# A change to a kernel

A Trainium2 kernel in raw Bass. Each change is traced through the code before it is run; then its result is given, and at the end why.

## The inputs

From the reference program:

~~~python
kernel_name = 'mk_conv_preact_d2_conv_nchw256_c097e9'
~~~

The reference program's inputs, by name, type and shape:

~~~text
x: float32 [4, 256, 64, 64]
L0_conv_cfc: float32 [256, 2]
L0_conv_theta_w: float32 [128, 256]
L0_conv_theta_b: float32 [128]
L0_conv_phi_w: float32 [128, 256]
L0_conv_phi_b: float32 [128]
L0_conv_g_w: float32 [128, 256]
L0_conv_g_b: float32 [128]
L0_conv_out_w: float32 [256, 128]
L0_conv_out_b: float32 [256]
L1_conv_w_qkv: float32 [768, 256]
L1_conv_w_out: float32 [256, 256]
L1_conv_b_out: float32 [256]
L1_conv_g: float32 [256]
~~~

## The kernel

This version passes the check below. Parts that the changes do not touch are left out, as marked.

~~~python
from contextlib import ExitStack
import concourse.bass as bass
from concourse import mybir
ALU = mybir.AluOpType
ACT = mybir.ActivationFunctionType
F32 = mybir.dt.float32
F32R = mybir.dt.float32r
AX = mybir.AxisListType
P = 128
N, C, L = 4, 256, 4096
KT = C // P
CH = C // 2
CK = 512
NCK = L // CK
QT = CK // P
NQ = 4
QW = L // NQ
JQ = QW // P
JT = L // P
GROUPS = 32
GC = C // GROUPS
EPS_GN = 1e-5
EPS_STD = 1e-5
EPS_LN = 1e-5
HEADS, DH = 8, 32
C_CFC0, C_CFC1, C_THB, C_PHB, C_GB, C_OUTB, C_BOUT, C_LNG = 0, 2, 4, 5, 6, 7, 9, 11
N_PAR = 13
def nonlocal_block(nc, x, par, wth, wph, wg, wout, x1):
    ctx = ExitStack()
    with ctx:
        def sb(name, shape, dt=F32):
            return ctx.enter_context(nc.sbuf_tensor(name, shape, dt))
        def sem(name):
            return ctx.enter_context(nc.semaphore(name))
# ... lines 35 to 57 left out
        tick = sb("tick", [P, 3])
        bst = sb("bst", [P, KT, NCK, 6])
        mv = sb("mv", [P, KT, 2])
# ... lines 61 to 68 left out
        psA = ctx.enter_context(nc.psum_tensor("psA", [P, 2, 2 * CK], F32))
        psT = ctx.enter_context(nc.psum_tensor("psT", [P, 3, CK], F32))
        psO = ctx.enter_context(nc.psum_tensor("psO", [P, CK], F32))
        w_loaded = sem("w_loaded")
        x_loaded = sem("x_loaded")
# ... lines 74 to 79 left out
        step = sem("step")
# ... lines 81 to 105 left out
        A_IMG = NCK + NCK * QT * NQ
        def a_idx(n, b, t, c):
            return n * A_IMG + NCK + b * (QT * NQ) + t * NQ + c
        T_STAGE = JT + 1 + KT + 1
        T_IMG = 2 + NCK * T_STAGE - 2
        T_INV, T_OUT, T_TH = JT, JT + 1, JT + 1 + KT
        assert T_STAGE % 3 == 0 and T_IMG % 3 == 0
        def t_base(n, b):
            late = 1 if isinstance(b, int) and b == NCK - 1 else 0
            return n * T_IMG + 2 + b * T_STAGE - late
        def t_slot(e, k):
            return (2 + k - e) % 3
        def cell(par, t, q):
            return probs[:, (t * NQ + q) if par == 0 else (q * NQ + t), :]
# ... lines 120 to 123 left out
        def _(sp):
            for dst, src in ((wth_s[:], wth.rearrange("(k p) o -> p k o", p=P)),
                             (wph_s[:], wph.rearrange("(k p) o -> p k o", p=P)),
                             (wg_s[:], wg.rearrange("(k p) o -> p k o", p=P)),
                             (wout_s[:], wout[:, :]), (pr[:], par[:, :])):
                sp.dma_start(dst, src).then_inc(w_loaded, 16)
            def stage(n, b, has_th):
                sp.wait_ge(res_free, 16 * (n * NCK + b + 1))
                sp.dma_start(res[:], x_v[n, :, :, bass.ds(b * CK, CK)]).then_inc(res_loaded, 16)
                if has_th:
                    sp.wait_ge(t_ready, n * T_IMG + b * T_STAGE + 2)
                    sp.dma_start(sq[:], x_v[n, :, :, bass.ds((b + 2) * CK, CK)]).then_inc(sq_loaded, 16)
                sp.wait_ge(t_used, t_base(n, b) + T_TH)
                sp.dma_start(x1_v[n, :, :, bass.ds(b * CK, CK)], res[:]).then_inc(res_free, 16)
            with sp.Fori(0, N) as n:
                for k in range(KT):
                    sp.dma_start(xs[:, k, :], x_v[n, :, k, :]).then_inc(x_loaded, 16)
                sp.dma_start(sq[:], x_v[n, :, :, 0:CK]).then_inc(sq_loaded, 16)
                sp.wait_ge(t_ready, n * T_IMG + 1)
                sp.dma_start(sq[:], x_v[n, :, :, CK:2 * CK]).then_inc(sq_loaded, 16)
                with sp.Fori(0, (NCK - 2) // 2) as pair:
                    for e in range(2):
                        stage(n, pair * 2 + e, True)
                stage(n, NCK - 2, False)
                stage(n, NCK - 1, False)
            sp.wait_ge(res_free, 16 * (N * NCK + 1))
        @block.gpsimd
        def _(pool):
            pool.memset(ident[:], 0.0).then_inc(const_step, 1)
            pool.memset(ones[:], 1.0).then_inc(consts, 1)
            pool.memset(tick[:], 0.0).then_inc(res_free, 16)
            pool.memset(grp[:], 1.0 / GC).then_inc(const_step, 1)
            pool.wait_ge(const_step, 2)
            pool.affine_select(out=ident[:], in_=ident[:], compare_op=ALU.not_equal, fill=1.0, base=0,
                               pattern=[[-1, P]], channel_multiplier=1).then_inc(consts, 1)
            gv = grp[:].rearrange("p (a c) -> p a c", c=GC)
            pool.affine_select(out=gv, in_=gv, compare_op=ALU.is_ge, fill=0.0, base=0,
                               pattern=[[-GC, P // GC], [0, GC]], channel_multiplier=1).then_inc(const_step, 1)
            pool.wait_ge(const_step, 3)
            pool.affine_select(out=gv, in_=gv, compare_op=ALU.is_ge, fill=0.0, base=GC - 1,
                               pattern=[[GC, P // GC], [0, GC]], channel_multiplier=-1).then_inc(consts, 1)
            def carry(i):
                pool.tensor_tensor(tick[:, i:i + 1], ab[:, 0, 0:1], ab[:, 0, 0:1], ALU.add)
            def s_block(n, b):
                pool.wait_ge(sq_loaded, 16 * (n * NCK + b + 1))
                carry(0)
                for k in range(KT):
                    ins = pool.tensor_scalar(sq[:, k, :], sq[:, k, :], ab[:, 0, k:k + 1], ab[:, 1, k:k + 1],
                                             ALU.mult, ALU.add)
                ins.then_inc(sq_ready, 1)
            def stage(n, b, has_th):
                pool.wait_ge(res_loaded, 16 * (n * NCK + b + 1))
                carry(2)
                for k in range(KT):
                    ins = pool.tensor_scalar(res[:, k, :], res[:, k, :], ab[:, 2, k:k + 1], ab[:, 1, k:k + 1],
                                             ALU.mult, ALU.add)
                ins.then_inc(res_ready, 1)
                if has_th:
                    s_block(n, b + 2)
            with pool.Fori(0, N) as n:
                pool.wait_ge(ab_ready, n + 1)
                s_block(n, 0)
                s_block(n, 1)
                with pool.Fori(0, (NCK - 2) // 2) as pair:
                    for e in range(2):
                        stage(n, pair * 2 + e, True)
                stage(n, NCK - 2, False)
                stage(n, NCK - 1, False)
# ... lines 192 to 195 left out
            def three_pass(out, lh, ll, rh, rl, start, stop):
                pe.matmul(out, lh, rh, start=start, stop=False)
                pe.matmul(out, ll, rh, start=False, stop=False)
                return pe.matmul(out, lh, rl, start=False, stop=stop)
            def theta(n, b, idx, slot):
                pe.wait_ge(sq_ready, n * NCK + b + 1)
                if idx is not None:
                    pe.wait_ge(t_used, idx - 2)
                for k in range(KT):
                    ins = pe.matmul(psT[:, slot, :], wth_s[:, k, :], sq[:, k, :], start=(k == 0), stop=(k == KT - 1))
                ins.then_inc(t_ready, 1)
            def scores(n, b, t, c):
                pe.wait_ge(a_used, a_idx(n, b, t, c) - 1)
                for h in range(2):
                    cols = slice(c * QW + h * CK, c * QW + (h + 1) * CK)
                    q = slice(t * P, (t + 1) * P)
                    ins = three_pass(psA[:, c % 2, h * CK:(h + 1) * CK], th_h[:, q], th_l[:, q],
                                     phi_h[:, cols], phi_l[:, cols], True, True)
                ins.then_inc(scored, 1)
            def turn(n, b, e, par, j):
                base = t_base(n, b)
                if j % JQ == 0:
                    pe.wait_ge(exped, (n * NCK + b + 1) * QT * NQ - NQ + j // JQ + 1)
                pe.wait_ge(t_used, base + max(j - 2, -1))
                for t in range(QT):
                    ins = pe.transpose(psT[:, t_slot(e, j), t * P:(t + 1) * P],
                                       cell(par, t, j // JQ)[:, (j % JQ) * P:(j % JQ + 1) * P], ident[:])
                ins.then_inc(t_ready, 1)
            def weigh(n, b, j):
                pe.wait_ge(t_used, t_base(n, b) + j + 1)
                s = j % 4
                ins = three_pass(psO[:, :], gT_h[:, j, :], gT_l[:, j, :], pT_h[:, s, :], pT_l[:, s, :],
                                 j == 0, j == JT - 1)
                if j == JT - 1:
                    ins.then_inc(pv_done, 1)
# ... lines 231 to 298 left out
            def exp(n, b, par, t, c):
                if c == 0:
                    act.wait_ge(negmax, (n * NCK + b) * QT + t + 1)
                act.activation(cell(par, t, c), cell(par, t, c), ACT.Exp, bias=nm[:, t:t + 1],
                               accum_out=den[:, par, t, c:c + 1]).then_inc(exped, 1)
            def theta_h(n, idx, slot):
                act.wait_ge(t_ready, idx + 1)
                act.activation(th_h[:], psT[:, slot, :], ACT.Identity,
                               bias=pr[:, C_THB:C_THB + 1]).then_inc(thh_ready, 1)
            def prob_h(n, b, e, j):
                act.wait_ge(t_ready, t_base(n, b) + j + 1)
                act.activation(pT_h[:, j % 4, :], psT[:, t_slot(e, j), :], ACT.Copy).then_inc(pTh_ready, 1)
# ... lines 311 to 367 left out
        def _(dve):
            def evac(n, b, par, t, c):
                dve.wait_ge(scored, (n * NCK + b) * QT * NQ + t * NQ + c + 1)
                dve.tensor_scalar(cell(par, t, c), psA[:, c % 2, :], 1.0, None, ALU.mult, ALU.max,
                                  accum_out=mx[:, t, c:c + 1]).then_inc(a_used, 1)
            def neg_max(n, b, t):
                dve.wait_ge(a_used, a_idx(n, b, t, NQ))
                dve.tensor_reduce(nm[:, t:t + 1], mx[:, t, :], AX.X, ALU.max, negate=True).then_inc(negmax, 1)
            def low(out, ps, bias, high):
                if bias is None:
                    return dve.tensor_tensor(out, ps, high.bitcast(F32), ALU.subtract)
                return dve.scalar_tensor_tensor(out=out, in0=ps, scalar=bias, in1=high.bitcast(F32),
                                                op0=ALU.add, op1=ALU.subtract)
            def theta_l(n, b, slot):
                dve.wait_ge(thh_ready, n * NCK + b + 1)
                low(th_l[:], psT[:, slot, :], pr[:, C_THB:C_THB + 1], th_h[:]).then_inc(t_used, 1)
            def prob_l(n, b, e, j):
                dve.wait_ge(pTh_ready, (n * NCK + b) * JT + j + 1)
                low(pT_l[:, j % 4, :], psT[:, t_slot(e, j), :], None, pT_h[:, j % 4, :]).then_inc(t_used, 1)
            def inverse_sums(n, b, par):
                dve.wait_ge(exped, (n * NCK + b + 1) * QT * NQ)
                dve.tensor_reduce(dsum[:, 0, :], den[:, par, :, :], AX.X, ALU.add).then_inc(sums, 1)
                dve.wait_ge(sums, (n * NCK + b) * 2 + 1)
                dve.reciprocal(dsum[:, 1, :], dsum[:, 0, :]).then_inc(sums, 1)
                dve.wait_ge(sums, (n * NCK + b) * 2 + 2)
                for t in range(QT):
                    ins = dve.tensor_scalar(dg[:, t, :], ident[:], dsum[:, 1, t:t + 1], None, ALU.mult)
                ins.then_inc(dg_ready, 1)
            def stage(n, b, e, par, has_a, has_th):
# ... lines 397 to 411 left out
                dve.wait_ge(rb_ready, n * NCK + b + 1)
                dve.tensor_tensor(o_n[:], psO[:], rb[:], ALU.mult).then_inc(t_used, 1)
                if has_a:
                    for c in range(1, NQ):
# ... lines 416 to 418 left out
                for k in range(KT):
                    dve.wait_ge(t_ready, t_base(n, b) + T_OUT + k + 1)
                    dve.scalar_tensor_tensor(out=res[:, k, :], in0=psT[:, t_slot(e, T_OUT + k), :],
                                             scalar=pr[:, C_OUTB + k:C_OUTB + k + 1], in1=res[:, k, :],
                                             op0=ALU.add, op1=ALU.add).then_inc(t_used, 1)
                if has_th:
                    theta_l(n, b + 2, t_slot(e, T_TH))
            dve.wait_ge(consts, 3)
            dve.wait_ge(w_loaded, 80)
            with dve.Fori(0, N) as n:
                count = [0]
                def link(ins, wait=True):
                    count[0] += 1
                    ins.then_inc(step, 1)
                    if wait:
                        dve.wait_ge(step, n * STEPS + count[0])
                tt, ts_ = dve.tensor_tensor, dve.tensor_scalar
                dve.wait_ge(x_loaded, 32 * (n + 1))
                for k in range(KT):
                    for c in range(NCK):
# ... lines 439 to 476 left out
                def s_chunk(c):
                    cols = slice(c * CK, (c + 1) * CK)
                    ts_(xs[:, 1, cols], xs[:, 1, cols], ab[:, 0, 1:2], ab[:, 1, 1:2],
                        ALU.mult, ALU.add).then_inc(s1_ready, 1)
                s_chunk(0)
                s_chunk(1)
# ... lines 483 to 506 left out
def linear_attention_block(nc, x1, par, wqkv, wout, y):
    ctx = ExitStack()
    with ctx:
        def sb(name, shape, dt=F32):
            return ctx.enter_context(nc.sbuf_tensor("l1_" + name, shape, dt))
        def sem(name):
            return ctx.enter_context(nc.semaphore("l1_" + name))
        xb = sb("xb", [P, 2, KT, L])
# ... lines 515 to 531 left out
        ident = sb("ident", [P, P])
        omean = sb("omean", [P, P])
        grp = sb("grp", [P, P])
        tick = sb("tick", [P, 1])
        bst = sb("bst", [P, KT, NCK, 6])
        mv = sb("mv", [P, KT, 2])
        me = sb("me", [P, 2, KT])
# ... lines 539 to 541 left out
        epsc = sb("epsc", [P, 1])
# ... lines 543 to 547 left out
        room = vT[:].rearrange("p j c -> p (j c)")
        sqr = room[:, 0:4 * CK].rearrange("p (a o c) -> p a o c", a=2, o=KT)
        zb = room[:, 4 * CK:8 * CK].rearrange("p (a o c) -> p a o c", a=2, o=KT)
        ssq = room[:, 8 * CK:10 * CK].rearrange("p (a c) -> p a c", a=2)
        std = room[:, 10 * CK:12 * CK].rearrange("p (a c) -> p a c", a=2)
        rstd = room[:, 12 * CK:13 * CK]
        ps = ctx.enter_context(nc.psum_tensor("l1_ps", [P, 8, CK], F32))
        w_loaded = sem("w_loaded")
        x_loaded = [sem("x_loaded0"), sem("x_loaded1")]
        y_stored = sem("y_stored")
# ... lines 558 to 560 left out
        wl_ready = sem("wl_ready")
        b_mean = sem("b_mean")
        bc_ready = sem("bc_ready")
        step = sem("step")
        root = sem("root")
        gp_done = sem("gp_done")
        t_normed = sem("t_normed")
# ... lines 568 to 586 left out
        m_step = sem("m_step")
        m_mm = sem("m_mm")
        y_mm = sem("y_mm")
        sq_ready = sem("sq_ready")
        ss_ready = sem("ss_ready")
        var_mm = sem("var_mm")
        std_ready = sem("std_ready")
        rstd_ready = sem("rstd_ready")
        z_ready = sem("z_ready")
        y_ready = sem("y_ready")
        NP = NCK * 2
        NS = NCK * KT
        x1_v = x1.rearrange("n (k p) l -> n p k l", p=P)
        y_v = y.rearrange("n (k p) l -> n p k l", p=P)
        def chunk(c):
            return bass.ds(c * CK, CK)
        block = ctx.enter_context(nc.Block())
        @block.sync
        def _(sp):
            for dst, src in ((wf, wqkv.rearrange("(k p) o -> p k o", p=P)),
                             (wo[:], wout.rearrange("(k p) o -> p k o", p=P)), (pr[:], par[:, :])):
                sp.dma_start(dst, src).then_inc(w_loaded, 16)
            for n in range(2):
                for k in range(KT):
                    sp.dma_start(xb[:, n, k, :], x1_v[n, :, k, :]).then_inc(x_loaded[n], 16)
            for n in range(2, N):
                sp.wait_ge(y_stored, 16 * NCK * (n - 1))
                for k in range(KT):
                    sp.dma_start(xb[:, n % 2, k, :], x1_v[n, :, k, :]).then_inc(x_loaded[n % 2], 16)
            sp.wait_ge(y_stored, 16 * NCK * N)
        @block.gpsimd
        def _(pool):
            pool.memset(ident[:], 0.0).then_inc(const_step, 1)
            pool.memset(grp[:], 1.0 / GC).then_inc(const_step, 1)
            pool.memset(omean[:], 1.0 / C).then_inc(consts, 1)
            pool.memset(epsc[:], EPS_LN).then_inc(consts, 1)
            pool.memset(cm[:], 0.0).then_inc(consts, 1)
            pool.wait_ge(const_step, 2)
            pool.affine_select(out=ident[:], in_=ident[:], compare_op=ALU.not_equal, fill=1.0, base=0,
                               pattern=[[-1, P]], channel_multiplier=1).then_inc(consts, 1)
            gv = grp[:].rearrange("p (a c) -> p a c", c=GC)
            pool.affine_select(out=gv, in_=gv, compare_op=ALU.is_ge, fill=0.0, base=0,
                               pattern=[[-GC, P // GC], [0, GC]], channel_multiplier=1).then_inc(const_step, 1)
            pool.wait_ge(const_step, 3)
            pool.affine_select(out=gv, in_=gv, compare_op=ALU.is_ge, fill=0.0, base=GC - 1,
                               pattern=[[GC, P // GC], [0, GC]], channel_multiplier=-1).then_inc(consts, 1)
            def t_low(n, c, buf):
                pool.wait_ge(th_ready, n * NCK + c + 1)
                pool.tensor_tensor(t_l[:, buf, :, :], tf[:], t_h[:, buf, :, :].bitcast(F32),
                                   ALU.subtract).then_inc(tl_ready, 1)
            def q_norm(n, c, h):
                pool.wait_ge(q_inv, n * NP + c * 2 + h + 1)
                v = qs[:, h, :, :].rearrange("p t (a d) -> p (t a) d", d=DH)
                pool.tensor_tensor(v, v, rq[:, h, 2, :].unsqueeze(2).to_broadcast([P, 2 * HEADS, DH]),
                                   ALU.mult).then_inc(q_normed, 1)
            def chunk_qkv(n, c, buf, more):
                q_norm(n, c, 0)
                if more:
                    t_low(n, c + 1, 1 - buf)
                q_norm(n, c, 1)
            with pool.Fori(0, N) as n:
                t_low(n, 0, 0)
                with pool.Fori(0, NCK // 2 - 1) as pair:
                    for e in range(2):
                        chunk_qkv(n, pair * 2 + e, e, True)
                chunk_qkv(n, NCK - 2, 0, True)
                chunk_qkv(n, NCK - 1, 1, False)
                with pool.Fori(0, NCK // 2) as pair:
                    for e in range(2):
                        pool.wait_ge(sq_ready, n * NCK + pair * 2 + e + 1)
                        pool.tensor_tensor(ssq[:, e, :], sqr[:, e, 0, :], sqr[:, e, 1, :],
                                           ALU.add).then_inc(ss_ready, 1)
        @block.tensor
        def _(pe):
# ... lines 661 to 666 left out
            pe.wait_ge(wh_ready, KT)
            pe.wait_ge(wl_ready, KT)
            def qv(n, c, buf, h, first):
                if not first:
                    pe.wait_ge(v_copied, n * NP + c * 2 + h - 1)
                for t in range(2):
                    at = slice((2 * h + t) * P, (2 * h + t + 1) * P)
                    for k in range(KT):
                        for i, (a, b) in enumerate(((t_h, wh), (t_l, wh), (t_h, wl))):
                            ins = pe.matmul(ps[:, 2 * h + t, :], a[:, buf, k, at], b[:, k, 0:2 * C],
                                            start=(k == 0 and i == 0), stop=(k == KT - 1 and i == 2))
                ins.then_inc(qv_mm, 1)
            def k_proj(n, c, buf, o, first):
                if not first:
                    pe.wait_ge(k_copied, n * NS + c * KT + o - 1)
                w = slice((4 + o) * P, (5 + o) * P)
                for k in range(KT):
                    for i, (a, b) in enumerate(((wh, t_h), (wl, t_h), (wh, t_l))):
                        ins = pe.matmul(ps[:, 4 + o, :], a[:, k, w], b[:, buf, k, :],
                                        start=(k == 0 and i == 0), stop=(k == KT - 1 and i == 2))
                ins.then_inc(k_mm, 1)
            def q_turn(n, c, h, first):
                pe.wait_ge(q_normed, n * NP + c * 2 + h + 1)
                if not first:
                    pe.wait_ge(q_copied, n * NP + c * 2 + h - 1)
                for o in range(KT):
                    for t in range(2):
                        ins = pe.transpose(ps[:, 6 + h, (2 * o + t) * P:(2 * o + t + 1) * P],
                                           qs[:, h, t, o * P:(o + 1) * P], ident[:])
                ins.then_inc(q_turned, 1)
            def chunk_qkv(n, c, buf, first, second=False):
                pe.wait_ge(tl_ready, n * NCK + c + 1)
                pe.wait_ge(th_ready, n * NCK + c + 1)
                qv(n, c, buf, 0, first)
                if not first:
                    q_turn(n, c - 1, 1, second)
                k_proj(n, c, buf, 0, first)
                qv(n, c, buf, 1, first)
                q_turn(n, c, 0, first)
                k_proj(n, c, buf, 1, first)
            def k_turn(n, c, o, first):
                pe.wait_ge(k_exped, n * NS + c * KT + o + 1)
                if not first:
                    pe.wait_ge(kT_ready, n * NS + c * KT + o - 1)
                for t in range(QT):
                    ins = pe.transpose(ps[:, 4 + o, t * P:(t + 1) * P], ke[:, o, t * P:(t + 1) * P], ident[:])
                ins.then_inc(k_turned, 1)
            def context(n, c, o, start, stop):
                pe.wait_ge(kT_ready, n * NS + c * KT + o + 1)
                for t in range(QT):
                    ins = pe.matmul(ps[:, 6 + o, 0:P], kT[:, o, t * P:(t + 1) * P],
                                    vT[:, c * QT + t, o * P:(o + 1) * P],
                                    start=(start and t == 0), stop=(stop and t == QT - 1),
                                    skip_group_check=True)
                ins.then_inc(ctx_mm, 1)
            def y_prod(n, c, par, first):
                if not first:
                    pe.wait_ge(z_ready, n * NCK + c - 1)
                for o in range(KT):
                    for g in range(KT):
                        ins = pe.matmul(ps[:, 2 * par + o, :], mTc[:, g, o * P:(o + 1) * P], q[:, g, chunk(c)],
                                        start=(g == 0), stop=(g == KT - 1))
                ins.then_inc(y_mm, 1)
            def var(n, c, par):
                pe.wait_ge(ss_ready, n * NCK + c + 1)
                pe.matmul(ps[:, 4 + par, :], omean[:], ssq[:, par, :], start=True, stop=True).then_inc(var_mm, 1)
            with pe.Fori(0, N) as n:
                pe.wait_ge(step, n * G_STEPS + 4)
                pe.matmul(ps[:, 6, 0:2 * KT], grp[:], me[:].rearrange("p a k -> p (a k)"),
                          start=True, stop=True).then_inc(gp_done, 1)
                chunk_qkv(n, 0, 0, True)
                chunk_qkv(n, 1, 1, False, True)
                with pe.Fori(1, NCK // 2) as pair:
                    for e in range(2):
# ... lines 741 to 753 left out
                for o in range(KT):
                    context(n, NCK - 1, o, False, True)
                pe.wait_ge(m_step, n * M_STEPS + 3)
                for g in range(KT):
                    ins = pe.transpose(ps[:, 0, g * P:(g + 1) * P], cm[:, g, :], ident[:])
                ins.then_inc(m_mm, 1)
                pe.wait_ge(m_step, n * M_STEPS + 4)
                for g in range(KT):
                    ins = pe.matmul(ps[:, 1, g * C:(g + 1) * C], cT[:, g, :], wo[:, g, :], start=True, stop=True)
                ins.then_inc(m_mm, 1)
                pe.wait_ge(m_step, (n + 1) * M_STEPS)
                y_prod(n, 0, 0, True)
                y_prod(n, 1, 1, True)
                var(n, 0, 0)
# ... lines 768 to 773 left out
        def _(act):
# ... lines 775 to 779 left out
            act.wait_ge(consts, 5)
            def t_high(n, c, buf):
                act.wait_ge(t_normed, n * NCK + c + 1)
                act.activation(t_h[:, buf, :, :], tf[:], ACT.Copy).then_inc(th_ready, 1)
            def q_exp(n, c, h):
                act.wait_ge(q_shifted, n * NP + c * 2 + h + 1)
                act.activation(qs[:, h, :, :], qs[:, h, :, :], ACT.Exp).then_inc(q_exped, 1)
            def v_copy(n, c, h):
                act.activation(vT[:, bass.ds(c * QT + 2 * h, 2), :], ps[:, 2 * h:2 * h + 2, C:2 * C],
                               ACT.Copy).then_inc(v_copied, 1)
            def q_copy(n, c, h):
                act.wait_ge(q_turned, n * NP + c * 2 + h + 1)
                act.activation(q[:, :, bass.ds(c * CK + h * 2 * P, 2 * P)],
                               ps[:, 6 + h, :].rearrange("p (o t) -> p o t", o=KT), ACT.Copy).then_inc(q_copied, 1)
            def chunk_qkv(n, c, buf, first, more):
                q_exp(n, c, 0)
                v_copy(n, c, 0)
                if more:
                    t_high(n, c + 1, 1 - buf)
                if not first:
                    q_copy(n, c - 1, 1)
                q_exp(n, c, 1)
                v_copy(n, c, 1)
                q_copy(n, c, 0)
            def k_exp(n, c, o, first):
                if not first:
                    act.wait_ge(k_turned, n * NS + c * KT + o - 1)
                act.activation(ke[:, o, :], kraw[:, o, chunk(c)], ACT.Exp, bias=kcol[:, 0, o:o + 1],
                               accum_out=kst[:, o, 1, bass.ds(c, 1)]).then_inc(k_exped, 1)
            def square(n, c, par):
                act.wait_ge(y_mm, n * NCK + c + 1)
                for o in range(KT):
                    ins = act.activation(sqr[:, par, o, :], ps[:, 2 * par + o, :], ACT.Square, bias=bc[:, o:o + 1])
                ins.then_inc(sq_ready, 1)
            def deviation(n, c, par):
                act.wait_ge(var_mm, n * NCK + c + 1)
                act.activation(std[:, par, :], ps[:, 4 + par, :], ACT.Sqrt, bias=epsc[:, 0:1]).then_inc(std_ready, 1)
            def store(n, c):
                act.wait_ge(y_ready, n * NCK + c + 1)
                act.dma_start(y_v[n, :, :, chunk(c)], xb[:, n % 2, :, chunk(c)]).then_inc(y_stored, 16)
            act.wait_ge(bc_ready, 2)
            with act.Fori(0, N) as n:
                act.wait_ge(step, n * G_STEPS + G_ROOT)
                act.activation(sm[:, 4, :], sm[:, 3, :], ACT.Sqrt).then_inc(root, 1)
                t_high(n, 0, 0)
                chunk_qkv(n, 0, 0, True, True)
                chunk_qkv(n, 1, 1, False, True)
                with act.Fori(1, NCK // 2 - 1) as pair:
                    for e in range(2):
# ... lines 829 to 835 left out
                with act.Fori(1, NCK) as c:
                    for o in range(KT):
                        k_exp(n, c, o, False)
                square(n, 0, 0)
                square(n, 1, 1)
                deviation(n, 0, 0)
                with act.Fori(1, NCK // 2) as pair:
                    for e in range(2):
                        square(n, pair * 2 + e, e)
                        deviation(n, pair * 2 + e - 1, 1 - e)
                        store(n, pair * 2 + e - 2)
                deviation(n, NCK - 1, 1)
                store(n, NCK - 2)
                store(n, NCK - 1)
                act.wait_ge(y_stored, 16 * NCK * (n + 1))
        @block.vector
        def _(dve):
            dve.wait_ge(w_loaded, 48)
            dve.wait_ge(consts, 5)
            dve.wait_ge(b_mean, 1)
            dve.tensor_copy(msum[:, 0, 0:1], ps[:, 0, 0:1]).then_inc(bc_ready, 1)
            dve.wait_ge(bc_ready, 1)
            dve.tensor_scalar(bc[:], pr[:, C_BOUT:C_BOUT + KT], msum[:, 0, 0:1], None,
# ... lines 859 to 865 left out
            def heads(ap):
                return ap.rearrange("p t (a d) -> p t a d", d=DH)
            def t_norm(n, c, half, first=False):
                if not first:
                    dve.wait_ge(tl_ready, n * NCK + c)
                for k in range(KT):
                    ins = dve.tensor_scalar(tf[:, k, :], xb[:, half, k, chunk(c)], ab[:, 0, k:k + 1],
                                            ab[:, 1, k:k + 1], ALU.mult, ALU.add)
                ins.then_inc(t_normed, 1)
            def q_shift(n, c, h):
                i = n * NP + c * 2 + h
                dve.wait_ge(qv_mm, i + 1)
                src = heads(ps[:, 2 * h:2 * h + 2, 0:C])
                dve.tensor_reduce(rq[:, h, 0, :], src, AX.X, ALU.max).then_inc(q_maxed, 1)
                dve.wait_ge(q_maxed, i + 1)
                dve.tensor_tensor(heads(qs[:, h, :, :]), src,
                                  rq[:, h, 0, :].rearrange("p (t a) -> p t a", t=2).unsqueeze(3)
                                  .to_broadcast([P, 2, HEADS, DH]), ALU.subtract).then_inc(q_shifted, 1)
            def q_sum(n, c, h):
                i = n * NP + c * 2 + h
                dve.wait_ge(q_exped, i + 1)
                dve.tensor_reduce(rq[:, h, 1, :], heads(qs[:, h, :, :]), AX.X, ALU.add).then_inc(q_summed, 1)
                dve.wait_ge(q_summed, i + 1)
                dve.reciprocal(rq[:, h, 2, :], rq[:, h, 1, :]).then_inc(q_inv, 1)
            def k_copy(n, c, o):
                dve.wait_ge(k_mm, n * NS + c * KT + o + 1)
                dve.tensor_scalar(kraw[:, o, chunk(c)], ps[:, 4 + o, :], 1.0, None, ALU.mult, ALU.max,
                                  accum_out=kst[:, o, 0, bass.ds(c, 1)]).then_inc(k_copied, 1)
            def kT_copy(n, c, o, first):
                if not first:
                    dve.wait_ge(ctx_mm, n * NS + c * KT + o - 1)
                dve.wait_ge(k_turned, n * NS + c * KT + o + 1)
                dve.tensor_copy(kT[:, o, :], ps[:, 4 + o, :]).then_inc(kT_ready, 1)
            def z_and_y(n, c, par, half):
                dve.wait_ge(std_ready, n * NCK + c + 1)
                dve.reciprocal(rstd, std[:, par, :]).then_inc(rstd_ready, 1)
                dve.wait_ge(rstd_ready, n * NCK + c + 1)
                for o in range(KT):
                    ins = dve.scalar_tensor_tensor(out=zb[:, par, o, :], in0=ps[:, 2 * par + o, :], scalar=bc[:, o:o + 1],
                                                   in1=rstd, op0=ALU.add, op1=ALU.mult)
                ins.then_inc(z_ready, 1)
                dve.wait_ge(z_ready, n * NCK + c + 1)
                for o in range(KT):
                    at = xb[:, half, o, chunk(c)]
                    ins = dve.scalar_tensor_tensor(out=at, in0=zb[:, par, o, :], scalar=pr[:, C_LNG + o:C_LNG + o + 1],
                                                   in1=at, op0=ALU.mult, op1=ALU.add)
                ins.then_inc(y_ready, 1)
            with dve.Fori(0, N // 2) as two:
              for half in range(2):
                n = two * 2 + half
                count = [0]
                def link(ins):
                    count[0] += 1
                    ins.then_inc(step, 1)
                    dve.wait_ge(step, n * G_STEPS + count[0])
                tt = dve.tensor_tensor
                dve.wait_ge(x_loaded[half], two * 32 + 32)
                for k in range(KT):
                    for c in range(NCK):
                        ins = dve.bn_stats(bst[:, k, c, :], xb[:, half, k, c * CK:(c + 1) * CK])
                link(ins)
                dve.memset(tick[:], 0.0)
                for k in range(KT):
                    ins = dve.bn_aggr(mv[:, k, :], bst[:, k, :, :])
                link(ins)
                mean, var = mv[:, :, 0], mv[:, :, 1]
                dve.tensor_copy(me[:, 0, :], mean)
                link(tt(sm[:, 0, :], mean, mean, ALU.mult))
                link(tt(me[:, 1, :], sm[:, 0, :], var, ALU.add))
                dve.wait_ge(gp_done, n + 1)
                link(dve.tensor_copy(gs[:].rearrange("p a k -> p (a k)"), ps[:, 6, 0:2 * KT]))
                link(tt(sm[:, 1, :], gs[:, 0, :], gs[:, 0, :], ALU.mult))
                link(tt(sm[:, 2, :], gs[:, 1, :], sm[:, 1, :], ALU.subtract))
                link(dve.tensor_scalar(sm[:, 3, :], sm[:, 2, :], EPS_GN, None, ALU.add))
                assert count[0] == G_ROOT
                dve.wait_ge(root, n + 1)
                link(dve.reciprocal(ab[:, 0, :], sm[:, 4, :]))
                link(dve.scalar_tensor_tensor(out=ab[:, 1, :], in0=gs[:, 0, :], scalar=-1.0, in1=ab[:, 0, :],
                                              op0=ALU.mult, op1=ALU.mult))
                assert count[0] == G_STEPS
                t_norm(n, 0, half, True)
                def chunk_qk(c):
                    q_shift(n, c, 0)
                    k_copy(n, c, 0)
                    q_sum(n, c, 0)
                    q_shift(n, c, 1)
                    k_copy(n, c, 1)
                    q_sum(n, c, 1)
# ... lines 954 to 956 left out
                chunk_qk(NCK - 1)
                dve.wait_ge(k_copied, (n + 1) * NS)
                dve.tensor_reduce(kcol[:, 0, :], kst[:, :, 0, :], AX.X, ALU.max, negate=True).then_inc(k_negmax, 1)
                for o in range(KT):
                    kT_copy(n, 0, o, True)
                with dve.Fori(1, NCK) as c:
                    for o in range(KT):
                        kT_copy(n, c, o, False)
                m = [n * M_STEPS]
                def mlink(ins):
                    m[0] = m[0] + 1
                    ins.then_inc(m_step, 1)
                    dve.wait_ge(m_step, m[0])
                dve.wait_ge(k_exped, (n + 1) * NS)
                mlink(dve.tensor_reduce(kcol[:, 1, :], kst[:, :, 1, :], AX.X, ALU.add))
                mlink(dve.reciprocal(kcol[:, 2, :], kcol[:, 1, :]))
# ... lines 973 to 987 left out
                for g in range(KT):
                    ins = dve.tensor_scalar(mTc[:, g, :], mT[:, g, :], msum[:, 1, g:g + 1], None, ALU.add)
                ins.then_inc(m_step, 1)
                with dve.Fori(0, NCK // 2) as pair:
                    for e in range(2):
                        z_and_y(n, pair * 2 + e, e, half)
G_ROOT, G_STEPS, M_STEPS = 8, 10, 8
def program(nc, x, par, wth, wph, wg, wout, wqkv, wo, y):
    x1 = nc.dram_tensor("x1_between", [N, C, L], F32, kind="Internal").ap()
    nonlocal_block(nc, x, par, wth, wph, wg, wout, x1)
    linear_attention_block(nc, x1, par, wqkv, wo, y)
def kernel(**inputs):
# ... lines 1000 to 1002 left out
    def columns(a):
        return np.asarray(a).reshape(-1, P).T
    i = {name: np.asarray(a) for name, a in inputs.items()}
    par = np.concatenate([columns(a) for a in (
        i["L0_conv_cfc"][:, 0], i["L0_conv_cfc"][:, 1], i["L0_conv_theta_b"], i["L0_conv_phi_b"], i["L0_conv_g_b"],
        i["L0_conv_out_b"], i["L1_conv_b_out"], i["L1_conv_g"])], axis=1)
# ... lines 1009 to 1013 left out
    for name, a in arrays.items():
        fed[f"in_{name}"] = np.ascontiguousarray(a)
        args.append(nc.dram_tensor(f"in_{name}", a.shape, mybir.dt.from_np(a.dtype), kind="ExternalInput").ap())
    args.append(nc.dram_tensor("out_y", [N, C, L], F32, kind="ExternalOutput").ap())
# ... lines 1018 to 1021 left out
~~~

## The check

Each version is built for the chip and then run in the instruction-level simulator with its race detector on. The run must end, and the outputs must be finite and agree with the reference within bounds. A version can fail by a data race, a semaphore race, a deadlock, NaN or inf, wrong values, a read of memory that it has not written, or a refusal by the build. The simulator fills memory that was never written with NaN and refuses most reads of bytes that still belong to an earlier tile.

## Change 1, to the kernel above

~~~diff
--- before.py
+++ after.py
@@ -532,7 +532,7 @@
         ident = sb("ident", [P, P])
         omean = sb("omean", [P, P])
         grp = sb("grp", [P, P])
-        tick = sb("tick", [P, 1])
+        tick = sb("tick", [P, 2])
         bst = sb("bst", [P, KT, NCK, 6])
         mv = sb("mv", [P, KT, 2])
         me = sb("me", [P, 2, KT])
@@ -549,8 +549,8 @@
         sqr = room[:, 0:4 * CK].rearrange("p (a o c) -> p a o c", a=2, o=KT)
         zb = room[:, 4 * CK:8 * CK].rearrange("p (a o c) -> p a o c", a=2, o=KT)
         ssq = room[:, 8 * CK:10 * CK].rearrange("p (a c) -> p a c", a=2)
-        std = room[:, 10 * CK:12 * CK].rearrange("p (a c) -> p a c", a=2)
-        rstd = room[:, 12 * CK:13 * CK]
+        logv = room[:, 10 * CK:12 * CK].rearrange("p (a c) -> p a c", a=2)
+        rstd = room[:, 12 * CK:14 * CK].rearrange("p (a c) -> p a c", a=2)
         ps = ctx.enter_context(nc.psum_tensor("l1_ps", [P, 8, CK], F32))
         w_loaded = sem("w_loaded")
         x_loaded = [sem("x_loaded0"), sem("x_loaded1")]
@@ -561,6 +561,7 @@
         wl_ready = sem("wl_ready")
         b_mean = sem("b_mean")
         bc_ready = sem("bc_ready")
+        stats = sem("stats")
         step = sem("step")
         root = sem("root")
         gp_done = sem("gp_done")
@@ -590,7 +591,7 @@
         sq_ready = sem("sq_ready")
         ss_ready = sem("ss_ready")
         var_mm = sem("var_mm")
-        std_ready = sem("std_ready")
+        log_ready = sem("log_ready")
         rstd_ready = sem("rstd_ready")
         z_ready = sem("z_ready")
         y_ready = sem("y_ready")
@@ -610,10 +611,11 @@
                 for k in range(KT):
                     sp.dma_start(xb[:, n, k, :], x1_v[n, :, k, :]).then_inc(x_loaded[n], 16)
             for n in range(2, N):
-                sp.wait_ge(y_stored, 16 * NCK * (n - 1))
+                sp.wait_ge(y_stored, 16 * (NCK * (n - 1) + 1))
                 for k in range(KT):
                     sp.dma_start(xb[:, n % 2, k, :], x1_v[n, :, k, :]).then_inc(x_loaded[n % 2], 16)
-            sp.wait_ge(y_stored, 16 * NCK * N)
+            sp.sem_inc(x_loaded[N % 2], 16 * KT)
+            sp.wait_ge(y_stored, 16 * (NCK * N + 1))
         @block.gpsimd
         def _(pool):
             pool.memset(ident[:], 0.0).then_inc(const_step, 1)
@@ -621,6 +623,7 @@
             pool.memset(omean[:], 1.0 / C).then_inc(consts, 1)
             pool.memset(epsc[:], EPS_LN).then_inc(consts, 1)
             pool.memset(cm[:], 0.0).then_inc(consts, 1)
+            pool.memset(tick[:, 1:2], 0.0).then_inc(y_stored, 16)
             pool.wait_ge(const_step, 2)
             pool.affine_select(out=ident[:], in_=ident[:], compare_op=ALU.not_equal, fill=1.0, base=0,
                                pattern=[[-1, P]], channel_multiplier=1).then_inc(consts, 1)
@@ -644,13 +647,14 @@
                 if more:
                     t_low(n, c + 1, 1 - buf)
                 q_norm(n, c, 1)
+            t_low(0, 0, 0)
             with pool.Fori(0, N) as n:
-                t_low(n, 0, 0)
                 with pool.Fori(0, NCK // 2 - 1) as pair:
                     for e in range(2):
                         chunk_qkv(n, pair * 2 + e, e, True)
                 chunk_qkv(n, NCK - 2, 0, True)
                 chunk_qkv(n, NCK - 1, 1, False)
+                t_low(n + 1, 0, 0)
                 with pool.Fori(0, NCK // 2) as pair:
                     for e in range(2):
                         pool.wait_ge(sq_ready, n * NCK + pair * 2 + e + 1)
@@ -698,12 +702,12 @@
                 pe.wait_ge(tl_ready, n * NCK + c + 1)
                 pe.wait_ge(th_ready, n * NCK + c + 1)
                 qv(n, c, buf, 0, first)
+                k_proj(n, c, buf, 0, first)
                 if not first:
                     q_turn(n, c - 1, 1, second)
-                k_proj(n, c, buf, 0, first)
                 qv(n, c, buf, 1, first)
+                k_proj(n, c, buf, 1, first)
                 q_turn(n, c, 0, first)
-                k_proj(n, c, buf, 1, first)
             def k_turn(n, c, o, first):
                 pe.wait_ge(k_exped, n * NS + c * KT + o + 1)
                 if not first:
@@ -730,10 +734,12 @@
             def var(n, c, par):
                 pe.wait_ge(ss_ready, n * NCK + c + 1)
                 pe.matmul(ps[:, 4 + par, :], omean[:], ssq[:, par, :], start=True, stop=True).then_inc(var_mm, 1)
-            with pe.Fori(0, N) as n:
-                pe.wait_ge(step, n * G_STEPS + 4)
+            def group_means(n):
+                pe.wait_ge(step, n * G_STEPS + 3)
                 pe.matmul(ps[:, 6, 0:2 * KT], grp[:], me[:].rearrange("p a k -> p (a k)"),
                           start=True, stop=True).then_inc(gp_done, 1)
+            group_means(0)
+            with pe.Fori(0, N) as n:
                 chunk_qkv(n, 0, 0, True)
                 chunk_qkv(n, 1, 1, False, True)
                 with pe.Fori(1, NCK // 2) as pair:
@@ -761,6 +767,7 @@
                 for g in range(KT):
                     ins = pe.matmul(ps[:, 1, g * C:(g + 1) * C], cT[:, g, :], wo[:, g, :], start=True, stop=True)
                 ins.then_inc(m_mm, 1)
+                group_means(n + 1)
                 pe.wait_ge(m_step, (n + 1) * M_STEPS)
                 y_prod(n, 0, 0, True)
                 y_prod(n, 1, 1, True)
@@ -811,17 +818,21 @@
                 for o in range(KT):
                     ins = act.activation(sqr[:, par, o, :], ps[:, 2 * par + o, :], ACT.Square, bias=bc[:, o:o + 1])
                 ins.then_inc(sq_ready, 1)
-            def deviation(n, c, par):
+            def inverse_deviation(n, c, par):
                 act.wait_ge(var_mm, n * NCK + c + 1)
-                act.activation(std[:, par, :], ps[:, 4 + par, :], ACT.Sqrt, bias=epsc[:, 0:1]).then_inc(std_ready, 1)
+                act.activation(logv[:, par, :], ps[:, 4 + par, :], ACT.Ln, bias=epsc[:, 0:1]).then_inc(log_ready, 1)
+                act.wait_ge(log_ready, n * NCK + c + 1)
+                act.activation(rstd[:, par, :], logv[:, par, :], ACT.Exp, scale=-0.5).then_inc(rstd_ready, 1)
             def store(n, c):
                 act.wait_ge(y_ready, n * NCK + c + 1)
                 act.dma_start(y_v[n, :, :, chunk(c)], xb[:, n % 2, :, chunk(c)]).then_inc(y_stored, 16)
             act.wait_ge(bc_ready, 2)
-            with act.Fori(0, N) as n:
+            def next_image(n):
                 act.wait_ge(step, n * G_STEPS + G_ROOT)
                 act.activation(sm[:, 4, :], sm[:, 3, :], ACT.Sqrt).then_inc(root, 1)
                 t_high(n, 0, 0)
+            next_image(0)
+            with act.Fori(0, N) as n:
                 chunk_qkv(n, 0, 0, True, True)
                 chunk_qkv(n, 1, 1, False, True)
                 with act.Fori(1, NCK // 2 - 1) as pair:
@@ -836,18 +847,19 @@
                 with act.Fori(1, NCK) as c:
                     for o in range(KT):
                         k_exp(n, c, o, False)
+                next_image(n + 1)
+                act.wait_ge(y_stored, 16 * (n * NCK + 1))
                 square(n, 0, 0)
                 square(n, 1, 1)
-                deviation(n, 0, 0)
+                inverse_deviation(n, 0, 0)
                 with act.Fori(1, NCK // 2) as pair:
                     for e in range(2):
                         square(n, pair * 2 + e, e)
-                        deviation(n, pair * 2 + e - 1, 1 - e)
+                        inverse_deviation(n, pair * 2 + e - 1, 1 - e)
                         store(n, pair * 2 + e - 2)
-                deviation(n, NCK - 1, 1)
+                inverse_deviation(n, NCK - 1, 1)
                 store(n, NCK - 2)
                 store(n, NCK - 1)
-                act.wait_ge(y_stored, 16 * NCK * (n + 1))
         @block.vector
         def _(dve):
             dve.wait_ge(w_loaded, 48)
@@ -897,12 +909,10 @@
                 dve.wait_ge(k_turned, n * NS + c * KT + o + 1)
                 dve.tensor_copy(kT[:, o, :], ps[:, 4 + o, :]).then_inc(kT_ready, 1)
             def z_and_y(n, c, par, half):
-                dve.wait_ge(std_ready, n * NCK + c + 1)
-                dve.reciprocal(rstd, std[:, par, :]).then_inc(rstd_ready, 1)
                 dve.wait_ge(rstd_ready, n * NCK + c + 1)
                 for o in range(KT):
                     ins = dve.scalar_tensor_tensor(out=zb[:, par, o, :], in0=ps[:, 2 * par + o, :], scalar=bc[:, o:o + 1],
-                                                   in1=rstd, op0=ALU.add, op1=ALU.mult)
+                                                   in1=rstd[:, par, :], op0=ALU.add, op1=ALU.mult)
                 ins.then_inc(z_ready, 1)
                 dve.wait_ge(z_ready, n * NCK + c + 1)
                 for o in range(KT):
@@ -910,40 +920,52 @@
                     ins = dve.scalar_tensor_tensor(out=at, in0=zb[:, par, o, :], scalar=pr[:, C_LNG + o:C_LNG + o + 1],
                                                    in1=at, op0=ALU.mult, op1=ALU.add)
                 ins.then_inc(y_ready, 1)
-            with dve.Fori(0, N // 2) as two:
-              for half in range(2):
-                n = two * 2 + half
-                count = [0]
-                def link(ins):
-                    count[0] += 1
-                    ins.then_inc(step, 1)
-                    dve.wait_ge(step, n * G_STEPS + count[0])
-                tt = dve.tensor_tensor
-                dve.wait_ge(x_loaded[half], two * 32 + 32)
-                for k in range(KT):
-                    for c in range(NCK):
-                        ins = dve.bn_stats(bst[:, k, c, :], xb[:, half, k, c * CK:(c + 1) * CK])
-                link(ins)
-                dve.memset(tick[:], 0.0)
+            tt = dve.tensor_tensor
+            mean, var = mv[:, :, 0], mv[:, :, 1]
+            class Steps:
+                def __init__(self, sem, first, done=0):
+                    self.sem, self.first, self.done = sem, first, done
+                def __call__(self, ins):
+                    self.done += 1
+                    ins.then_inc(self.sem, 1)
+                    dve.wait_ge(self.sem, self.first + self.done)
+            def channel_means(n):
+                link = Steps(step, n * G_STEPS)
+                dve.wait_ge(stats, (n + 1) * NCK)
+                dve.memset(tick[:, 0:1], 0.0)
                 for k in range(KT):
                     ins = dve.bn_aggr(mv[:, k, :], bst[:, k, :, :])
                 link(ins)
-                mean, var = mv[:, :, 0], mv[:, :, 1]
                 dve.tensor_copy(me[:, 0, :], mean)
                 link(tt(sm[:, 0, :], mean, mean, ALU.mult))
                 link(tt(me[:, 1, :], sm[:, 0, :], var, ALU.add))
+            def norm_columns(n):
+                link = Steps(step, n * G_STEPS, 3)
                 dve.wait_ge(gp_done, n + 1)
                 link(dve.tensor_copy(gs[:].rearrange("p a k -> p (a k)"), ps[:, 6, 0:2 * KT]))
                 link(tt(sm[:, 1, :], gs[:, 0, :], gs[:, 0, :], ALU.mult))
                 link(tt(sm[:, 2, :], gs[:, 1, :], sm[:, 1, :], ALU.subtract))
                 link(dve.tensor_scalar(sm[:, 3, :], sm[:, 2, :], EPS_GN, None, ALU.add))
-                assert count[0] == G_ROOT
+                assert link.done == G_ROOT
                 dve.wait_ge(root, n + 1)
                 link(dve.reciprocal(ab[:, 0, :], sm[:, 4, :]))
                 link(dve.scalar_tensor_tensor(out=ab[:, 1, :], in0=gs[:, 0, :], scalar=-1.0, in1=ab[:, 0, :],
                                               op0=ALU.mult, op1=ALU.mult))
-                assert count[0] == G_STEPS
-                t_norm(n, 0, half, True)
+                assert link.done == G_STEPS
+            def chunk_stats(c, buf):
+                for k in range(KT):
+                    ins = dve.bn_stats(bst[:, k, bass.ds(c, 1), :].rearrange("p a s -> p (a s)"),
+                                       xb[:, buf, k, chunk(c)])
+                ins.then_inc(stats, 1)
+            dve.wait_ge(x_loaded[0], 16 * KT)
+            for c in range(NCK):
+                chunk_stats(c, 0)
+            channel_means(0)
+            norm_columns(0)
+            t_norm(0, 0, 0, True)
+            with dve.Fori(0, N // 2) as two:
+              for half in range(2):
+                n = two * 2 + half
                 def chunk_qk(c):
                     q_shift(n, c, 0)
                     k_copy(n, c, 0)
@@ -957,16 +979,16 @@
                 chunk_qk(NCK - 1)
                 dve.wait_ge(k_copied, (n + 1) * NS)
                 dve.tensor_reduce(kcol[:, 0, :], kst[:, :, 0, :], AX.X, ALU.max, negate=True).then_inc(k_negmax, 1)
+                dve.wait_ge(x_loaded[1 - half], two * 16 * KT + 16 * KT * (1 + half))
                 for o in range(KT):
                     kT_copy(n, 0, o, True)
+                chunk_stats(0, 1 - half)
                 with dve.Fori(1, NCK) as c:
                     for o in range(KT):
                         kT_copy(n, c, o, False)
-                m = [n * M_STEPS]
-                def mlink(ins):
-                    m[0] = m[0] + 1
-                    ins.then_inc(m_step, 1)
-                    dve.wait_ge(m_step, m[0])
+                    chunk_stats(c, 1 - half)
+                channel_means(n + 1)
+                mlink = Steps(m_step, n * M_STEPS)
                 dve.wait_ge(k_exped, (n + 1) * NS)
                 mlink(dve.tensor_reduce(kcol[:, 1, :], kst[:, :, 1, :], AX.X, ALU.add))
                 mlink(dve.reciprocal(kcol[:, 2, :], kcol[:, 1, :]))
@@ -988,10 +1010,12 @@
                 for g in range(KT):
                     ins = dve.tensor_scalar(mTc[:, g, :], mT[:, g, :], msum[:, 1, g:g + 1], None, ALU.add)
                 ins.then_inc(m_step, 1)
+                norm_columns(n + 1)
+                t_norm(n + 1, 0, 1 - half, True)
                 with dve.Fori(0, NCK // 2) as pair:
                     for e in range(2):
                         z_and_y(n, pair * 2 + e, e, half)
-G_ROOT, G_STEPS, M_STEPS = 8, 10, 8
+G_ROOT, G_STEPS, M_STEPS = 7, 9, 8
 def program(nc, x, par, wth, wph, wg, wout, wqkv, wo, y):
     x1 = nc.dram_tensor("x1_between", [N, C, L], F32, kind="Internal").ap()
     nonlocal_block(nc, x, par, wth, wph, wg, wout, x1)
~~~

### Trace

1. The hunks in order:
   - `tick` becomes [P, 2].
   - `std` becomes `logv` (room 10–12 CK), and `rstd` becomes two slots (12–14 CK).
   - New semaphore `stats`; `std_ready` becomes `log_ready`.
   - SP: waits on `y_stored` shift by 16, and a `sem_inc` on `x_loaded[0]` (N=4) follows the loads.
   - Pool: a memset of `tick[:, 1:2]` gives `y_stored` +16, and `t_low(n+1,0,0)` moves before the `ssq` loop.
   - PE: `k_proj` and `q_turn` change order, and `group_means(n+1)` (bank 6) moves into the tail of image n.
   - ACT: Ln then Exp replaces Sqrt plus reciprocal, `next_image(n+1)` moves before `square`, and the `y_stored` wait moves.
   - DVE: `chunk_stats` interleaves with `kT_copy`; `channel_means`, `norm_columns` and `t_norm(n+1)` move into image n.
   - `G_ROOT` and `G_STEPS` become 7 and 9.

2. Step counts. `channel_means` links three times: `bn_aggr`, mean squared, `me[:, 1]`. `norm_columns` starts at 3 and links four times to 7 (`G_ROOT`), then twice to 9. PE waits for `n * G_STEPS + 3`, the `me[:, 1]` link. The counts agree for n=0 (3, 7, 9) and n=4 (39, 43, 45).

3. `stats`. There are eight increments before the loop and eight in each of four images, 40 in all. `channel_means(4)` waits for 5·8 = 40. `bst` is rewritten by DVE only after the earlier `bn_aggr`, whose link was waited for.

4. `x_loaded`. At n=0 the wait is `x_loaded[1]` ≥ 32, at n=1 `x_loaded[0]` ≥ 64, at n=2 `x_loaded[1]` ≥ 64, and at n=3 `x_loaded[0]` ≥ 96. Can `sem_inc` of 32 stand in for image 2's unfinished load? It follows SP's wait for 16·(8·2+1), meaning image 1 is stored. Image 1's stores come from `z_and_y(1)`, which DVE issues after its own wait for 64, so that wait has already passed. At n=3 half 0 holds image 2's finished output: finite data, used only for the discarded image 4.

5. `y_stored`. The memset gives 16. ACT waits for 16·(8n+1) before `square` of image n, hence before any store of image n. Image n's DMA increments therefore cannot fill a wait meant for image n−1. SP's reload of a half waits for the same totals. The tick columns are disjoint between Pool and DVE.

6. Room aliasing. `vT` is 32·256 = 8192 floats = 16 CK, so 14 CK fits. Does `v_copy` of image n+1 overwrite `zb` or `rstd` still in use, now that ACT's closing wait is gone? `store(n, NCK - 1)` waits for `y_ready` ≥ 8(n+1), which DVE raises after its last `zb` read, and ACT is strict FIFO. That closes it.

7. `rstd[par]` reuse. `inverse_deviation(c)` waits on `var_mm(c)`. That comes after `ssq(c)`, `square(c)` and `y_prod(c)`, and the last waits on `z_ready` ≥ n·8+c−1, meaning z of chunk c−2 is done. Ln to Exp on ACT is closed by the `log_ready` wait. Ln and Exp are legal ScalarE functions.

8. `tf`, `t_h` and bank 6 reuse. DVE waited for `k_copied` ≥ (n+1)·NS before `t_norm(n+1,0)`. The last `k_proj` waited for `tl_ready` of chunk 7, so the `t_high` and `t_low` reads of `tf` are done and both `t_h` halves are free. Bank 6 is rewritten by `group_means(n+1)` after PE waited for `m_step` n·8+3 and +4. The lines that copy the contexts into `cm` are left out, though PE transposes `cm` after that +3. The next `q_turn` into bank 6 waits `q_normed`, which depends on DVE work after its `gs` copy.

9. Deadlock in the early handoff. DVE does `channel_means(n+1)`, the m chain, `norm_columns`, then `t_norm`. PE does `group_means` after its m products. ACT does `next_image` before `square`. Pool does `t_low` before `ssq`. No wait points backwards.

10. What holds PE between images? Before, PE began an image with `pe.wait_ge(step, n * G_STEPS + 4)`. DVE raised that step only after all `z_and_y` of the previous image. This wait is no longer at the image start; it now sits in `group_means(n+1)`, before `y_prod(n, 0, 0, True)`. What remains at the start of image n+1 is `pe.wait_ge(tl_ready, n * NCK + c + 1)` and the `th_ready` twin.

11. For n=0 to n=1 both need 9. `th_ready` = 9 comes from `next_image(1)`, which ACT runs before `square(0,0,0)`. `tl_ready` = 9 comes from Pool's `t_low(1,0,0)`, before image 0's first `ssq`. Both are met before `var(0,0)`, so they hold nothing back. `qv(1,0,0,0,True)` and `k_proj(..., True)` skip their bank waits because `first` is true.

12. What is then still using the banks? `y_prod(0,6)` filled banks 0 and 1, `y_prod(0,7)` banks 2 and 3. PE's last waits are `y_prod(0,7)`, on `z_ready` ≥ 6 (chunk 5), and `var(0,7)`, on `ss_ready` ≥ 8. ACT's last trip runs `square(6)`, id(5), `store(4)`, `square(7)`, id(6), `store(5)`, then id(7). So `ss_ready` = 8 follows `square(7)`, which ACT issues ahead of id(6). Nothing in that chain includes `rstd_ready` for chunk 6, so z(6) is not implied.

13. Consequence. After `var(0,7)` PE runs `qv(1,0,0,0)` with `start` into `ps[:, 0, :]` and `ps[:, 1, :]`. DVE's `z_and_y(0,6)` reads `ps[:, 2 * par + o, :]` with par 0, the same banks, after ACT's Ln and Exp for chunk 6. No edge orders that read before the write. `qv` with h=1 meets z(7) in banks 2 and 3 likewise. `k_proj(o=0)` writes bank 4, which Ln(6) reads, and `k_proj(o=1)` writes bank 5, which Ln(7) reads; neither is ordered after ACT.

14. Could a line close it? The end of PE's body (lines 768–773) is left out and the diff does not touch it. Its six lines have room for the pair loop, the last `var` and the ACT decorator. The old code needed no closing wait there, since `step` gave it. The wait with `z_ready` in `y_prod` lags by two chunks. The Trainium skill's PSUM page says hardware does not arbitrate TensorE writes against VectorE reads of one bank and quadrant, and that the software must guard by bank.

15. The reordering of `k_proj` and `q_turn` keeps the same waits and banks (4/5 against 6/7), and harms nothing.

16. Weighing. The counts, loads and room aliasing hold. The fault met first is the lost order at the first image boundary: PE's banks 0 and 1 (and 2 to 5) against late `z_and_y` and Ln reads of image 0. It is unordered on every schedule, so the race detector is expected to report it before any value is compared.

Verdict before the run: it fails with a data race (chance of passing: 5 in 100).

### Result

The version failed with a data race.

~~~text
PsumBankConflict: PSUM bank conflict (core 0): PE WRITE(l1_ps) and the earlier Activation READ(l1_ps) both use PSUM bank 4, partitions 0-31, and nothing orders them: the earlier instruction is Activation instruction #1855 and engine PE is only synchronized with Activation instructions through #1854.
Prior Instruction I-5707 : ACT Activation wait:S[l1_var_mm]>=R[Activation_tmp_5656] out=[dt.float32@l1_vT_set+5120:[[8192, 128], [1, 512]]] in=[dt.float32@l1_ps_set+2048:[[4096, 128], [1, 512]], dt.float32@l1_epsc_set:[[1, 128], [1, 1]], 1, 0] func=ActivationFunctionType.Ln  update:S[l1_log_ready]++1
Current Instruction I-4842 :  PE Matmult out=[dt.float32@l1_ps_set+2048:[[4096, 128], [1, 512]]] in=[dt.float32r@l1_t_h_set:[[2048, 128], [1, 512]], dt.float32r@l1_wh_set+512:[[1536, 128], [1, 128]]] start_tensor_calc=True stop_tensor_calc=False tile_size=(128, 128) tile_position=(0, 0) 
~~~

## Trying a fix

Step 13 found it: Matmult I-4842 is `k_proj` with o=0 writing bank 4, and Ln I-5707 is the Activation read #1855, which PE knows only through #1854. A `z_ready` wait at the image start covers banks 0 to 5 together.

~~~diff
--- before.py
+++ after.py
@@ -741,4 +741,5 @@
             group_means(0)
             with pe.Fori(0, N) as n:
+                pe.wait_ge(z_ready, n * NCK)
                 chunk_qkv(n, 0, 0, True)
                 chunk_qkv(n, 1, 1, False, True)
~~~

`z_ready` at 8n follows every DVE read of banks 0 to 3, and through `rstd_ready` every Exp and the Ln before it. For n=0 the wait is for 0. No cycle arises: the last z needs `var` of chunk 7, already issued by PE. The remaining risk is a second hazard in the early handoff, where left-out lines may alias buffers or reuse bank 6; the printed counts agree, so a pass is likely. Chance of passing: 83 in 100.

The patched version passed the check.

The run confirms the order that the one `z_ready` wait adds; the patched version was not run on a chip. It cures the fault and keeps the early handoff. It gives up some overlap: `qv` with h=0 needs only z of chunk 6, and `k_proj` only the Ln reads, yet both wait for z of chunk 7. That `var` of chunk 7 is already issued rests on left-out lines.

## Why change 1 failed

A matmul that skips its bank wait on the first trip needs an edge from the bank's last reader in the previous image. The old `step` wait gave it, through `z_and_y` and its wait on `std_ready`. The Trainium skill's PSUM page says that TensorE and ScalarE on one bank and quadrant are not arbitrated: on a chip an overlap raises an error and mostly spoils the read.

The trace in hindsight. The forecast of a data race was right, and steps 10 to 13 decided it. Step 16 puts banks 0 and 1 first and names banks 2 to 5 and the Ln reads beside them; the run reported the bank 4 pair that step 13 also names. Step 15 is wrong that the reordering harms nothing. In the old order `q_turn(n, c, 0, first)` stood ahead of `k_proj` with o=1, and its `q_normed` wait follows DVE's work on the new image, hence z of chunk 7 and Ln(7). That order alone would have kept bank 5 safe at the image boundary; the reordering took it away. The `qv` pairs lost their order when the old `step` wait left the image start, not by the reordering; no run reported them, and the patched version's wait orders them too.

Recounted, the deciding numbers hold: 9 for `th_ready` and `tl_ready`, and 6 for PE's last `z_ready` wait, which is z of chunk 5. Steps 8 and 14 lean on left-out lines; the message's "nothing orders them" settles the doubt of step 14 for bank 4.

To carry over. When a wait is moved earlier to overlap iterations, or an instruction is moved ahead of a wait, list every bank access that the wait ordered on each engine, and check that the later accesses, above all in first-trip branches which skip their own bank waits, still have an edge from them.
